# A change to a kernel

A Trainium2 kernel in raw Bass. Each change is traced through the code before it is run; then its result is given, and at the end why.

## The inputs

From the reference program:

~~~python
kernel_name = 'mk_flamingo_gated_d1_seqx_r4_47a221'
~~~

The reference program's inputs, by name, type and shape:

~~~text
x: float32 [8, 512, 256]
ctx_1024: float32 [8, 512, 256]
mask_Bx1x1xS2_ff0: float32 [8, 1, 1, 512]
g_xattn: float32 [1]
g_ffn: float32 [1]
L0_xattn_cq_w: float32 [256, 256]
L0_xattn_cq_b: float32 [256]
L0_xattn_ck_w: float32 [256, 256]
L0_xattn_ck_b: float32 [256]
L0_xattn_cv_w: float32 [256, 256]
L0_xattn_cv_b: float32 [256]
L0_xattn_co_w: float32 [256, 256]
L0_xattn_co_b: float32 [256]
L0_xattn_co_g: float32 [256]
L0_xattn_co_be: float32 [256]
L0_xattn_sq_w: float32 [256, 256]
L0_xattn_sq_b: float32 [256]
L0_xattn_sk_w: float32 [256, 256]
L0_xattn_sk_b: float32 [256]
L0_xattn_sv_w: float32 [256, 256]
L0_xattn_sv_b: float32 [256]
L0_xattn_so_w: float32 [256, 256]
L0_xattn_so_b: float32 [256]
L0_xattn_so_g: float32 [256]
L0_xattn_so_be: float32 [256]
L0_xattn_fi_w: float32 [256, 1024]
L0_xattn_fi_b: float32 [1024]
L0_xattn_fo_w: float32 [1024, 256]
L0_xattn_fo_b: float32 [256]
L0_xattn_fo_g: float32 [256]
L0_xattn_fo_be: float32 [256]
L0_ffn_rms_weight: float32 [256]
L0_ffn_gate_w: float32 [8, 256]
L0_ffn_w1: float32 [8, 896, 256]
L0_ffn_w2: float32 [8, 256, 896]
L0_ffn_w3: float32 [8, 896, 256]
~~~

## The kernel

This version passes the check below. Parts that the changes do not touch are left out, as marked.

~~~python
import concourse.bass as bass
from concourse import mybir
from contextlib import ExitStack
F32 = mybir.dt.float32
F32R = mybir.dt.float32r
BF16 = mybir.dt.bfloat16
U32 = mybir.dt.uint32
I32 = mybir.dt.int32
ALU = mybir.AluOpType
ACT = mybir.ActivationFunctionType
AX = mybir.AxisListType
P = 128
B, S, D = 8, 512, 256
H, DH = 16, 16
F = 1024
I = 896
NE = 8
QT = S // P
KD = D // P
KF = F // P
NP_ = H // 2
G = 4
# ... lines 23 to 28 left out
GT = 2
GR = GT * P
T = B * S
# ... lines 32 to 41 left out
MASK_ROW, MAX_ROW = 3 * DH, 3 * DH + 2
MAX_ROWS, SCORE_ROWS = MASK_ROW + 2, MAX_ROW + 2
STACKED = ((0, 1, 0), (0, 0, 1))
PERIOD_ITEMS = {0: [">k0"], 2: [">q0"], 4: ["<at3"], 6: ["<tb1"], 8: [">k1"], 10: ["<o0"],
                12: ["<o1"], 14: [">q1"], 16: ["at0"], 18: [">v0"], 20: [">v1"], 22: ["at1"],
                24: [">>in0"], 26: ["tb0"], 28: [">>in1"], 30: ["at2"]}
X_MOMENTS = {7: 0, 8: 1, 9: 2, 10: 3, 11: 4}
SUM_MOMENTS = {13: 0, 15: 1, 16: 2, 18: 3, 19: 4}
START_ITEMS = ["in0", "in1", "k0", "q0", "k1", "q1", "v0", "v1", ">in0", ">in1"]
START_MAXIMA = {"v1": range(0, 16), ">in1": range(16, LEAD)}
END_ITEMS = ["at3", "tb1", "o0", "o1"]
STAGED = ("in", "k", "q", "tb")
POOL_ITEMS = [">k0", ">q0", "<tb1", "max2", ">k1", ">>norm", "max3", ">q1", "<finish", ">max0",
              ">>ctx0", ">>ctx1", ">>in0", "tb0", ">>in1", ">>resid", ">max1"]
# ... lines 56 to 61 stand in the diff
def kind_of(name):
    name = name.strip("<>")
    return name[:-1] if name[-1].isdigit() else name
def present(name, before, after, after2):
    if name.startswith("<"):
        return bool(before)
    if name.startswith(">>"):
        if not after2:
            return False
        return after2[0] or kind_of(name) not in ("ctx", "norm")
    if name.startswith(">"):
        return bool(after)
    return True
def in_turn(slots, places):
# ... lines 76 to 96 left out
def split_products(hi_l, lo_l, hi_r, lo_r):
    return [(hi_l, hi_r), (hi_l, lo_r), (lo_l, hi_r)]
def attention_phase(nc, ctx, A, scratch):
    sb = lambda name, shape, dt=F32: ctx.enter_context(nc.sbuf_tensor(name, shape, dt))
    sem = lambda name: ctx.enter_context(nc.semaphore(name))
    ident = A["ident"]
    w_hi = sb("w_hi", [P, 8, KD, D], F32R)
    w_lo = sb("w_lo", [P, 8, KD, D], F32R)
    rows = {n: sb("row_" + n, [P, D]) for n in ATTN_ROWS}
    cols = sb("cols", [P, 6 * KD])
    col_of = lambda l, what, mt: cols[:, 6 * l + 2 * what + mt:6 * l + 2 * what + mt + 1]
    K, V, O = 1, 2, 3
    neg_half = sb("neg_half", [P, QT])
    kst = sb("kst", [P, 2, NP_, S], F32R)
    qst = sb("qst", [P, 2, NP_, S], F32R)
# ... lines 112 to 114 left out
    with nc.sbuf_tensor("w_raw", [P, 8, KD, D], F32) as w_raw, \
            nc.sbuf_tensor("v_bias", [P, 2 * KD, P], F32) as v_bias, \
            nc.sbuf_tensor("mask_raw", [B + 1, S], F32) as mask_raw, \
            nc.sbuf_tensor("mask_hi", [B + 1, S], F32R) as mask_hi, \
            nc.sbuf_tensor("mask_lo", [B + 1, S], F32R) as mask_lo, \
            nc.psum_tensor("folded", [P, 2, D], F32) as folded, \
# ... lines 121 to 142 left out
        def _(dve):
# ... lines 144 to 155 left out
            dve.scalar_tensor_tensor(mask_lo[:, :], mask_raw[:, :], 1 / SCALE,
                                     mask_hi[:, :].bitcast(F32), ALU.mult, ALU.subtract) \
# ... lines 158 to 165 left out
            for j in range(0, 8, 2):
                dve.wait_ge(hi_made, j + 1)
                dve.tensor_tensor(w_lo[:, j], w_raw[:, j], w_hi[:, j].bitcast(F32), ALU.subtract)
# ... lines 169 to 173 left out
        def _(pe):
            pe.wait_ge(spread, 2 * KD)
            for l in range(2):
                for k in range(KD):
                    ins = pe.matmul(folded[:, l], v_bias[:, KD * l + k], w_raw[:, 4 * l + O, k],
                                    start=k == 0, stop=k == KD - 1)
            ins.then_inc(fold_mm, 1)
        @block.gpsimd
        def _(pool):
# ... lines 183 to 186 left out
            for j in range(1, 8, 2):
                pool.wait_ge(hi_made, j + 1)
                pool.tensor_tensor(w_lo[:, j], w_raw[:, j], w_hi[:, j].bitcast(F32), ALU.subtract)
    parts = sb("parts", [P, 2, 2, S], F32R)
    staged = sb("staged", [P, STAGES, S])
    probs = A["spare"]
    a_hi = sb("a_hi", [P, KD, S], F32R)
    a_lo = sb("a_lo", [P, KD, S], F32R)
    ctx_hi = sb("ctx_hi", [P, KD, S], F32R)
    ctx_lo = sb("ctx_lo", [P, KD, S], F32R)
    c_hi = sb("c_hi", [P, KD, S], F32R)
    c_lo = sb("c_lo", [P, KD, S], F32R)
    x_tok = sb("x_tok", [P, KEPT, QT, D])
    ctx_t = sb("ctx_t", [P, KD, S])
    at_tok = sb("at_tok", [P, QT, P])
    sum_tok = sb("sum_tok", [P, QT, D])
    ev = sb("ev", [P, S])
# ... lines 204 to 210 left out
    ps = ctx.enter_context(nc.psum_tensor("ps", [P, 8, S], F32))
    SCORE, MAXIMA, OUT, MISC = 0, SCORE_BANKS, SCORE_BANKS + MAX_BANKS, SCORE_BANKS + MAX_BANKS + 1
# ... lines 213 to 230 left out
    o_mm, sum_made = sem("o_mm"), sem("sum_made")
# ... lines 232 to 265 left out
    with nc.Block() as block:
        @block.sync
        def _(sp):
            def load_x(u, cross, b):
                if u:
                    sp.wait_ge(x_in, 16 * u)
                if u >= KEPT:
                    sp.wait_ge(sum_made, 2 * (u - KEPT + 1))
# ... lines 274 to 281 left out
            def load_mask(u, par, cross, b):
# ... lines 283 to 289 left out
                for half in range(2):
                    row = BLOCK * half + MASK_ROW
                    sp.dma_start(kst[row:row + 2, par, :, :].bitcast(F32),
                                 src.to_broadcast([2, NP_, S])).then_inc(mask_in, 16)
# ... lines 294 to 384 left out
        def _(pool):
            def spread_row(name):
                return rows[name][:, :].unsqueeze(1).to_broadcast([P, QT, D])
# ... lines 388 to 392 left out
            def split(hi, lo, source, up, ups, hi_made, lo_made, count):
# ... lines 394 to 396 left out
                pool.tensor_tensor(lo, source, hi.bitcast(F32), ALU.subtract) \
                    .then_inc(lo_made, 1)
            def item(name, stage, u, cross, b):
# ... lines 400 to 429 left out
                elif kind == "norm":
                    root(0, x_var, x_root, b + 1)
                    for qt in range(QT):
                        x = x_tok[:, u % KEPT, qt]
                        pool.tensor_scalar(x, x, mv[:, 0, qt, 0:1], rstd[:, 0, qt:qt + 1],
                                           ALU.subtract, ALU.mult).then_inc(x_normed, 1)
# ... lines 436 to 440 left out
                elif kind == "finish":
                    root(1, t_var, t_root, u + 1)
                    for qt in range(QT):
                        pool.tensor_scalar(sum_tok[:, qt], sum_tok[:, qt], mv[:, 1, qt, 0:1],
                                           rstd[:, 1, qt:qt + 1], ALU.subtract, ALU.mult) \
# ... lines 446 to 483 left out
        def _(act):
            held = {}
            def up(ready, done, count, bank, stage, name, u, b, bias=None):
# ... lines 487 to 490 left out
                if bias is None:
                    act.activation(staged[:, stage], ps[:, bank], ACT.Copy).then_inc(done, 1)
                else:
                    act.activation(staged[:, stage], ps[:, bank], ACT.Identity, bias=bias) \
                        .then_inc(done, 1)
            def item(name, bank, stage, u, cross, b, par):
# ... lines 497 to 506 left out
                elif kind == "v":
                    act.wait_ge(v_mm, u * 2 + n + 1)
                    act.activation(vaug[:, par, 2 * n:2 * n + 2, :, 0:DH],
                                   ps[:, bank].rearrange("p (t h d) -> p t h d", t=2, d=DH),
                                   ACT.Copy).then_inc(v_made, 1)
# ... lines 512 to 518 left out
            def outputs(u, g):
                act.wait_ge(pv_mm, u * (NG * QT) + QT * g + QT)
                act.activation(ev[:, :], ps[:, OUT], ACT.Copy).then_inc(ev_made, 1)
# ... lines 522 to 526 left out
            def period(u, par, now, before, after, after2):
# ... lines 528 to 531 left out
                for s in range(SLOTS):
                    if s % 8 == 2 and (s > 8 or before):
                        outputs(u if s > 8 else u - 1, (s // 8 - 1) % NG)
                    for half in range(2):
# ... lines 536 to 539 left out
                        act.activation(probs[:, e % 8], ps[:, score_bank(e, par)], ACT.Exp,
# ... lines 541 to 554 left out
        def _(dve):
            def item(name, bank, u, cross, b, par):
                kind, n = kind_of(name), int(name[-1])
                bank += MISC
                if kind == "at":
                    dve.wait_ge(at_tr, u * NG + n + 1)
                    src = ps[:, bank].rearrange("p (q j d) -> p q j d", q=QT, j=G)
# ... lines 562 to 570 left out
                elif kind == "o":
# ... lines 572 to 576 left out
                    dve.tensor_tensor(sum_tok[:, 2 * n:2 * n + 2],
                                      ps[:, bank].rearrange("p (t d) -> p t d", t=2),
                                      x_tok[:, u % KEPT, 2 * n:2 * n + 2], ALU.add) \
                        .then_inc(sum_made, 1)
# ... lines 581 to 601 left out
            def sum_moments(step, u):
                if step == 0:
                    dve.wait_ge(sum_made, u * 2 + 2)
                    if u:
                        dve.wait_ge(t_aggr, u * QT)
                if step < QT:
                    spread(1, sum_tok, t_stats, step)
                else:
                    if u:
                        dve.wait_ge(t_normed, u * QT)
                    gather(1, t_stats, t_aggr, t_var, u)
            def reduce_max(u, m, par):
# ... lines 614 to 618 left out
                dve.tensor_reduce(nz[:, g % 2, place:place + 1], ps[:, max_bank(m, par)], AX.X,
# ... lines 620 to 636 left out
            def end(u, now):
# ... lines 638 to 640 left out
                for step in range(QT + 1):
                    sum_moments(step, u)
            def period(u, par, now, before, after, after2):
                banks = period_banks(before, after, after2)
                late = []
                for s in range(SLOTS):
# ... lines 647 to 655 left out
                    if before and s in SUM_MOMENTS:
                        sum_moments(SUM_MOMENTS[s], u - 1)
# ... lines 658 to 661 left out
        def _(pe):
            taken = {n: [] for n in range(MISC_BANKS)}
            def frees(name, u, b):
                kind, n = kind_of(name), int(name[-1])
                return {"in": lambda: (in_up, u * KD + n + 1),
# ... lines 667 to 671 left out
                        "o": lambda: (sum_made, u * 2 + n + 1)}[kind]()
            def turn(bank, src, mt):
                for qt in range(QT):
                    ins = pe.transpose(ps[:, bank, qt * P:(qt + 1) * P],
                                       src[:, qt, mt * P:(mt + 1) * P], ident[:, :])
                return ins
            def product(out, left, right):
                terms = [t for ls, rs in zip(left, right) for t in split_products(*ls, *rs)]
                for n, (l_, r_) in enumerate(terms):
                    ins = pe.matmul(out, l_, r_, start=n == 0, stop=n == len(terms) - 1)
                return ins
            def item(name, place, u, cross, b):
# ... lines 684 to 697 left out
                elif kind in ("k", "q"):
# ... lines 699 to 705 left out
                    product(ps[:, bank], [w("qk".index(kind), k, c) for k in range(KD)],
                            [(side[0][:, k], side[1][:, k]) for k in range(KD)]).then_inc(qk_mm, 1)
                elif kind == "v":
                    for t in range(2):
                        c = slice((2 * n + t) * P, (2 * n + t + 1) * P)
                        ins = product(ps[:, bank, t * D:(t + 1) * D],
                                      [(key_side[0][:, k, c], key_side[1][:, k, c]) for k in range(KD)],
                                      [w(V, k, slice(0, D)) for k in range(KD)])
                    ins.then_inc(v_mm, 1)
                elif kind == "at":
                    pe.wait_ge(ev_made, u * NG + n + 1)
                    for qt in range(QT):
                        ins = pe.transpose(ps[:, bank, qt * P:(qt + 1) * P],
                                           ev[:, qt * P:(qt + 1) * P], ident[:, :])
                    ins.then_inc(at_tr, 1)
# ... lines 721 to 723 left out
                elif kind == "o":
                    if n == 0:
                        pe.wait_ge(c_lo_made, u * KD + KD)
                    for t in range(2):
                        c = slice((2 * n + t) * P, (2 * n + t + 1) * P)
                        ins = product(ps[:, bank, t * D:(t + 1) * D],
                                      [(c_hi[:, k, c], c_lo[:, k, c]) for k in range(KD)],
                                      [w(O, k, slice(0, D)) for k in range(KD)])
                    ins.then_inc(o_mm, 1)
            def maximum(u, m, par):
# ... lines 734 to 745 left out
                pe.matmul(ps[:, max_bank(m, par)], queries[:, qt], kst[block, par, pair, :],
                          start=True, stop=True).then_inc(max_mm, 1)
            def score(u, e, par):
# ... lines 749 to 754 left out
                pe.matmul(ps[:, score_bank(e, par)], kst[block, par, pair, kt * P:(kt + 1) * P],
                          qst[block, par, pair, :], start=True, stop=True).then_inc(score_mm, 1)
            def values(u, g, kt, par):
# ... lines 758 to 763 left out
                for j in range(G):
                    ins = pe.matmul(ps[32 * j:32 * j + 32, OUT], vaug[:, par, kt, G * g + j],
                                    probs[:, (4 * kt + j) % 8], start=kt == 0, stop=kt == QT - 1,
                                    tile_position=(0, 32 * j))
                ins.then_inc(pv_mm, 1)
# ... lines 769 to 805 left out
def gelu_phase(nc, ctx, A, scratch):
    sb = lambda name, shape, dt=F32: ctx.enter_context(nc.sbuf_tensor(name, shape, dt))
    sem = lambda name: ctx.enter_context(nc.semaphore(name))
# ... lines 809 to 812 left out
    fo_hi = sb("fo_hi", [P, KF, D], F32R)
    fo_lo = sb("fo_lo", [P, KF, D], F32R)
    gate_hi = sb("gate_hi", [P, KD, NE], F32R)
    gate_lo = sb("gate_lo", [P, KD, NE], F32R)
    rows = {n: sb("row_" + n, [P, D]) for n in GELU_ROWS}
    fi_b = sb("fi_b", [P, KF])
    neg_half = sb("neg_half2", [P, 2 * QT])
    before = sb("before", [P, P], BF16)
    ones_sq = sb("ones_sq", [P, P], BF16)
    gate_raw = sb("gate_raw", [P, KD, NE])
    g_raw = sb("g_raw", [P, 2])
    fi_col = lambda mt: fi_b[:, mt:mt + 1]
    fi_raw, fo_raw = A["fi_raw"], A["fo_raw"]
    x2_tok = sb("x2_tok", [P, 3, QT, D])
    x_tok = sb("gx_tok", [P, 2, QT, D])
    s_tok = sb("s_tok", [P, QT, D])
    hn_tok = sb("hn_tok", [P, 2, QT, DX])
    a_hi = sb("g_hi", [P, 2, KD, S], F32R)
    a_lo = sb("g_lo", [P, 2, KD, S], F32R)
# ... lines 832 to 839 stand in the diff
    s_rstd = sb("s_rstd", [P, QT])
    y_var = sb("y_var", [P, 2, QT])
    y_rstd = sb("y_rstd", [P, 2, QT])
    coef = sb("coef", [P, 3, QT])
    settled = sb("g_settled", [P, 1])
    logits = sb("logits", [P, QT, NE])
    max8 = sb("max8", [P, QT, 8])
    idx8 = sb("idx8", [P, QT, 8], U32)
    onehot = sb("onehot", [P, 2, QT, NE])
    weighed = sb("weighed", [P, 2, QT, NE])
    place = sb("place", [P, QT, NE])
    chosen_f = sb("chosen_f", [P, QT, 2])
    slot_f = sb("slot_f", [P, 2 * QT])
    picks = sb("picks", [P, QT, NE], BF16)
    slot_now = sb("slot_now", [P, 2, 2 * QT], U32)
# ... lines 855 to 860 stand in the diff
        sem(n) for n in ("rows_in", "fi_hi_made", "fi_lo_made", "fo_hi_made", "fo_lo_made"))
    gate_hi_made, gate_lo_made, zeroed, ones_made, iota_made, tanh_made, scaled = (
        sem(n) for n in ("gate_hi_made", "gate_lo_made", "zeroed", "ones_made", "iota_made",
                         "tanh_made", "scaled"))
    x2_in = [sem(f"x2_in{k}") for k in range(3)]
    x_in = [sem("gx_in0"), sem("gx_in1")]
    tr_in, a_hi_made, a_lo_made = sem("g_tr_in"), sem("a_hi_made"), sem("a_lo_made")
    res_made, base_made = sem("g_res_made"), sem("base_made")
    fi_mm, gelu_made, in_hi_made, fo_mm, fo_done = (
        sem(n) for n in ("fi_mm", "gelu_made", "gin_hi_made", "fo_mm", "fo_done"))
    lo_pool, lo_dve = sem("lo_pool"), sem("lo_dve")
    sum_made = sem("g_sum_made")
    s_stats, s_aggr, s_var_made, s_root, gained, y_made = (
        sem(n) for n in ("s_stats", "s_aggr", "s_var_made", "s_root", "gained", "y_made"))
# ... lines 875 to 891 left out
    with nc.Block() as block:
        @block.sync
        def _(sp):
            def load_x2(b):
                if b >= 3:
                    sp.wait_ge(sum_made, (b - 2) * QT)
                sp.dma_start(x2_tok[:, b % 3], scratch["x2"][b]).then_inc(x2_in[b % 3], 16)
# ... lines 899 to 902 left out
            def store(b):
                sp.wait_ge(out_made, (b + 1) * QT)
                sp.dma_start(scratch["out"][b * S:(b + 1) * S, :].rearrange("(p q) d -> p q d", q=QT),
# ... lines 906 to 926 left out
        def _(pool):
            def row(name):
                return rows[name][:, :].unsqueeze(1).to_broadcast([P, QT, D])
            def residual(b):
                pool.wait_ge(x2_in[b % 3], loads(b, 3))
                pool.wait_ge(tr_in, b * KD + KD)
                pool.tensor_tensor(x2_tok[:, b % 3], x2_tok[:, b % 3], row("fo_b"), ALU.add) \
# ... lines 934 to 938 left out
            def s_root_of(b):
                pool.wait_ge(s_var_made, b + 1)
                pool.tensor_tensor(s_rstd[:, :], s_var[:, :], neg_half[:, 0:QT], ALU.pow) \
                    .then_inc(s_root, 1)
# ... lines 943 to 947 left out
            def scatter(b):
# ... lines 949 to 951 left out
                pool.iota(hn_tok[:, k, :, ROW], pattern=[[1, QT]], base=b * S, channel_multiplier=QT,
# ... lines 953 to 969 left out
            pool.tensor_scalar(first_row[:, :], experts[:, :], float(CAP), 0.0, ALU.mult, ALU.add) \
                .then_inc(iota_made, 1)
            pool.wait_ge(fo_hi_made, 1)
            pool.tensor_tensor(fo_lo[:, :, :], fo_raw[:, :, :], fo_hi[:, :, :].bitcast(F32),
                               ALU.subtract).then_inc(fo_lo_made, 1)
            pool.wait_ge(rows_in, 16 * n_rows)
            pool.wait_ge(tanh_made, 1)
            for n in ("fo_g", "fo_be"):
                pool.tensor_scalar(rows[n][:, :], rows[n][:, :], tanh_g[:, 0:1], 0.0, ALU.mult,
                                   ALU.add).then_inc(scaled, 1)
            pool.wait_ge(scaled, 2)
            def period(i, gelu, first, second, following):
                for s in range(KF):
                    if gelu and s == 1:
# ... lines 984 to 997 stand in the diff
            run(pool, period)
            for k in range(2):
                pool.wait_ge(scattered[k], scatters(B - 2 + k))
        @block.scalar
        def _(act):
            def high(dst, bank, done, ready, count, **scale):
                act.wait_ge(ready, count)
                act.activation(dst, ps[:, bank], ACT.Copy, **scale).then_inc(done, 1)
            def high_in(b, mt):
                high(a_hi[:, b % 2, mt], in_bank(b, mt), a_hi_made, tr_in, b * KD + mt + 1)
            def high_hn(b, mt):
                high(hn_hi[:, mt], BANK[f"hn{mt}"], hn_hi_made, tr_hn, b * KD + mt + 1,
                     scale=rms_col[:, mt:mt + 1])
            def output(b):
# ... lines 1012 to 1018 left out
            act.activation(fi_hi[:, :, :], fi_raw[:, :, :], ACT.Copy).then_inc(fi_hi_made, 1)
            high_in(0, 0)
            high_in(0, 1)
            act.wait_ge(rows_in, 16 * n_rows)
            act.activation(tanh_g[:, :], g_raw[:, :], ACT.Tanh).then_inc(tanh_made, 1)
            act.wait_ge(tanh_made, 1)
            act.activation(half_g[:, :], tanh_g[:, 1:2], ACT.Copy, scale=0.5)
            act.activation(gate_hi[:, :, :], gate_raw[:, :, :], ACT.Copy).then_inc(gate_hi_made, 1)
            def period(i, gelu, first, second, following):
                for s in range(KF):
                    if gelu:
                        act.wait_ge(fi_mm, i * KF + s + 1)
                        n, m = i * KF + s - 4, (s - 4) % KF
                        if n >= 0:
                            done = n // KF
                            if m in POOL_LO:
                                act.wait_ge(lo_pool, done * len(POOL_LO) + POOL_LO.index(m) + 1)
                            else:
                                act.wait_ge(lo_dve, done * len(DVE_LO) + DVE_LO.index(m) + 1)
# ... lines 1038 to 1057 stand in the diff
            def low_in(b, mt):
                dve.wait_ge(a_hi_made, b * KD + mt + 1)
                dve.tensor_tensor(a_lo[:, b % 2, mt], ps[:, in_bank(b, mt)],
                                  a_hi[:, b % 2, mt].bitcast(F32), ALU.subtract).then_inc(a_lo_made, 1)
            def low_hn(b, mt):
                dve.wait_ge(hn_hi_made, b * KD + mt + 1)
                dve.scalar_tensor_tensor(hn_lo[:, mt], ps[:, BANK[f"hn{mt}"]],
                                         rms_col[:, mt:mt + 1], hn_hi[:, mt].bitcast(F32),
# ... lines 1066 to 1080 stand in the diff
                    dve.wait_ge(made, b * QT + qt + 1)
                    dve.bn_stats(stats[:, n, qt], src[:, qt]).then_inc(in_stats, 1)
                dve.wait_ge(in_stats, (b + 1) * QT)
                dve.tensor_copy(settled[:, :], stats[:, n, 0, 0:1])
                for qt in range(QT):
                    dve.bn_aggr(mv[:, n, qt], stats[:, n, qt]).then_inc(in_aggr, 1)
                dve.wait_ge(in_aggr, (b + 1) * QT)
            def layer_moments(b):
                moments(0, s_tok, sum_made, s_stats, s_aggr, b)
                dve.tensor_scalar(s_var[:, :], mv[:, 0, :, 1], LN_EPS, None, ALU.add) \
                    .then_inc(s_var_made, 1)
                dve.wait_ge(scaled, 2)
                for qt in range(QT):
                    dve.scalar_tensor_tensor(s_tok[:, qt], s_tok[:, qt], mv[:, 0, qt, 0:1],
                                             rows["fo_g"][:, :], ALU.subtract, ALU.mult) \
                        .then_inc(gained, 1)
            def gated_sum(b):
                dve.wait_ge(s_root, b + 1)
                dve.wait_ge(base_made, b + 1)
                for qt in range(QT):
                    dve.wait_ge(gained, b * QT + qt + 1)
                    dve.scalar_tensor_tensor(x_tok[:, b % 2, qt], s_tok[:, qt], s_rstd[:, qt:qt + 1],
                                             x_tok[:, b % 2, qt], ALU.mult, ALU.add) \
                        .then_inc(y_made, 1)
            def sum_moments(b):
                moments(1, x_tok[:, b % 2], y_made, y_stats, y_aggr, b)
                dve.tensor_scalar(y_var[:, 0], mv[:, 1, :, 1], LN_EPS, None, ALU.add) \
                    .then_inc(y_var_made, 1)
                dve.tensor_scalar(y_var[:, 1], mv[:, 1, :, 1], 1.0 + RMS_EPS, RMS_EPS * LN_EPS,
                                  ALU.mult, ALU.add).then_inc(y_var_made, 1)
            def hidden(b):
                k = b % 2
                dve.wait_ge(y_root, b + 1)
                if b >= 2:
                    dve.wait_ge(scattered[b % 2], scatters(b - 2))
                for qt in range(QT):
                    dve.tensor_scalar(hn_tok[:, k, qt, 0:D], x_tok[:, k, qt], mv[:, 1, qt, 0:1],
                                      y_rstd[:, 1, qt:qt + 1], ALU.subtract, ALU.mult) \
                        .then_inc(hn_made, 1)
                if b:
                    dve.wait_ge(out_made, b * QT)
                dve.tensor_scalar(coef[:, 0], y_rstd[:, 0], tanh_g[:, 1:2], None, ALU.mult) \
                    .then_inc(coef_step, 1)
                dve.wait_ge(coef_step, 3 * b + 1)
                dve.scalar_tensor_tensor(coef[:, 1], coef[:, 0], -1.0, mv[:, 1, :, 0], ALU.mult,
                                         ALU.mult).then_inc(coef_step, 1)
                dve.tensor_scalar(coef[:, 2], coef[:, 0], 1.0, None, ALU.add).then_inc(coef_step, 1)
            def route_to_picks(b):
                k, n = b % 2, [0]
                def link(ins):
                    n[0] += 1
                    ins.then_inc(route, 1)
                def settle():
                    dve.wait_ge(route, b * ROUTE_STEPS + n[0])
                dve.wait_ge(lg_mm, b + 1)
                link(dve.tensor_copy(logits[:, :, :], ps[:, BANK["lg"], 0:QT * NE]
                                     .rearrange("p (q e) -> p q e", q=QT)))
                settle()
                dve.tensor_copy(settled[:, :], logits[:, 0, 0:1])
                for qt in range(QT):
                    link(dve.max(max8[:, qt], logits[:, qt]))
                settle()
                dve.tensor_copy(settled[:, :], max8[:, 0, 0:1])
                for qt in range(QT):
                    link(dve.max_index(idx8[:, qt], max8[:, qt], logits[:, qt]))
                settle()
                if b >= 2:
                    dve.wait_ge(scattered[b % 2], scatters(b - 2))
                link(dve.tensor_tensor(hn_tok[:, k, :, GAP], max8[:, :, 0], max8[:, :, 1],
                                       ALU.subtract))
                link(dve.tensor_copy(chosen_f[:, :, :], idx8[:, :, 0:2]))
                link(dve.tensor_copy(hn_tok[:, k, :, FIRST], idx8[:, :, 0]))
                link(dve.tensor_copy(running[:, 0], running[:, QT]))
                settle()
                for s in range(2):
                    link(dve.tensor_tensor(
                        onehot[:, s], experts[:, :].unsqueeze(1).to_broadcast([P, QT, NE]),
                        chosen_f[:, :, s].unsqueeze(2).to_broadcast([P, QT, NE]), ALU.is_equal))
                settle()
                dve.tensor_tensor(picks[:, :, :], onehot[:, 0], onehot[:, 1], ALU.add) \
                    .then_inc(picks_made, 1)
                return n[0]
            def route_to_slots(b, begun):
                n = [begun]
                def link(ins):
                    n[0] += 1
                    ins.then_inc(route, 1)
                    dve.wait_ge(route, b * ROUTE_STEPS + n[0])
                dve.wait_ge(rank_mm, b + 1)
                ranks = ps[:, BANK["rank"]]
                for qt in range(QT):
                    link(dve.tensor_tensor(running[:, qt + 1], ranks[:, (QT + qt) * NE:(QT + qt + 1) * NE],
                                           running[:, qt], ALU.add))
                link(dve.tensor_tensor(place[:, :, :],
                                       ranks[:, 0:QT * NE].rearrange("p (q e) -> p q e", q=QT),
                                       running[:, 0:QT], ALU.add))
                link(dve.tensor_tensor(place[:, :, :], place[:, :, :],
                                       first_row[:, :].unsqueeze(1).to_broadcast([P, QT, NE]),
                                       ALU.add))
                for s in range(2):
                    link(dve.tensor_tensor(weighed[:, s], onehot[:, s], place[:, :, :], ALU.mult))
                link(dve.tensor_reduce(slot_f[:, :], weighed[:, :, :, :].rearrange("p s q e -> p (s q) e"),
                                       AX.X, ALU.add))
                if b >= 2:
                    dve.wait_ge(scattered[b % 2], scatters(b - 2))
                dve.tensor_copy(slot_now[:, b % 2], slot_f[:, :]).then_inc(slots_made, 1)
                assert n[0] == ROUTE_STEPS, n[0]
            dve.memset(running[:, :, :], 0.0).then_inc(zeroed, 1)
            dve.wait_ge(A["gelu_weights_in"], 32)
            dve.tensor_copy(fo_hi[:, :, :], fo_raw[:, :, :]).then_inc(fo_hi_made, 1)
            dve.wait_ge(fi_hi_made, 1)
            dve.tensor_tensor(fi_lo[:, :, :], fi_raw[:, :, :], fi_hi[:, :, :].bitcast(F32),
                              ALU.subtract).then_inc(fi_lo_made, 1)
            low_in(0, 0)
            low_in(0, 1)
            dve.wait_ge(gate_hi_made, 1)
            dve.tensor_tensor(gate_lo[:, :, :], gate_raw[:, :, :], gate_hi[:, :, :].bitcast(F32),
                              ALU.subtract).then_inc(gate_lo_made, 1)
            dve.wait_ge(iota_made, 2)
            dve.wait_ge(zeroed, 1)
# ... lines 1201 to 1232 stand in the diff
            def turn(bank, src, mt):
                for qt in range(QT):
                    ins = pe.transpose(ps[:, bank, qt * P:(qt + 1) * P],
                                       src[:, qt, mt * P:(mt + 1) * P], ident[:, :])
                return ins
            def product(out, left, right):
                terms = [t for ls, rs in zip(left, right) for t in split_products(*ls, *rs)]
                for n, (l_, r_) in enumerate(terms):
                    ins = pe.matmul(out, l_, r_, start=n == 0, stop=n == len(terms) - 1)
                return ins
            def turn_in(b, mt):
                if mt == 0:
                    pe.wait_ge(x2_in[b % 3], loads(b, 3))
                if b:
                    pe.wait_ge(a_lo_made, b * KD + mt)
                turn(in_bank(b, mt), x2_tok[:, b % 3], mt).then_inc(tr_in, 1)
            def turn_hn(b, mt):
                if mt == 0:
                    pe.wait_ge(hn_made, b * QT + QT)
                    if b:
                        pe.wait_ge(slots_made, b)
                turn(BANK[f"hn{mt}"], hn_tok[:, b % 2, :, 0:D], mt).then_inc(tr_hn, 1)
            def second_product(b, mt):
                if b == 0 and mt == 0:
                    pe.wait_ge(fo_lo_made, 1)
                if mt in POOL_LO:
                    pe.wait_ge(lo_pool, b * len(POOL_LO) + POOL_LO.index(mt) + 1)
                else:
                    pe.wait_ge(lo_dve, b * len(DVE_LO) + DVE_LO.index(mt) + 1)
                for qt in range(QT):
# ... lines 1263 to 1272 stand in the diff
                if mt < KF - 1:
                    ins.then_inc(fo_mm, 1)
            for mt in range(KD):
                turn_in(0, mt)
            def period(i, gelu, first, second, following):
                for s in range(KF):
                    if gelu:
                        if s == 0:
                            pe.wait_ge(a_lo_made, i * KD + KD)
                            if i == 0:
                                pe.wait_ge(fi_lo_made, 1)
                        if i * KF + s >= 2:
                            pe.wait_ge(gelu_made, i * KF + s - 1)
                        c = slice(s * P, (s + 1) * P)
# ... lines 1287 to 1300 stand in the diff
                        pe.wait_ge(hn_lo_made, b * KD + KD)
                        for qt in range(QT):
                            c = slice(qt * P, (qt + 1) * P)
                            ins = product(ps[:, BANK["lg"], qt * NE:(qt + 1) * NE],
# ... lines 1305 to 1311 stand in the diff
                            pe.wait_ge(ones_made, 4)
                        pe.wait_ge(picks_made, i - 1)
                        flat = picks[:, :, :].rearrange("p q e -> p (q e)")
                        pe.matmul(ps[:, BANK["rank"], 0:QT * NE], before[:, :], flat, start=True,
# ... lines 1316 to 1322 stand in the diff
    sb = lambda name, shape, dt=F32: ctx.enter_context(nc.sbuf_tensor(name, shape, dt))
    sem = lambda name: ctx.enter_context(nc.semaphore(name))
    ident, experts, running = A["ident"], A["experts"], A["running"]
    table = sb("table", [P, 2, STEPS], I32)
    half_g, rms_col = A["half_g"], A["rms_col"]
    expert_of = sb("expert_of", [P, STEPS])
    w_raw = sb("we_raw", [P, 3, KD * I])
    raw_in = [sem(f"raw_in{c}") for c in range(3)]
    counts_i = sb("counts_i", [P, NE], I32)
    zeros = sb("zeros", [P, GT, DX])
    ps = ctx.enter_context(nc.psum_tensor("ps_e", [P, 8, 512], F32))
    with nc.sbuf_tensor("steps_f", [P, STEPS], F32) as steps_f, \
            nc.sbuf_tensor("firsts", [P, NE], F32) as firsts, \
            nc.sbuf_tensor("need", [P, NE], F32) as need, \
# ... lines 1337 to 1339 left out
            nc.sbuf_tensor("found", [P, 6, STEPS], F32) as found, \
# ... lines 1341 to 1351 left out
        def _(dve):
            n = [0]
            def step(ins):
                n[0] += 1
                ins.then_inc(chain_sem, 1)
# ... lines 1357 to 1378 left out
            expert, begun, spare, inside, row = (found[:, m] for m in range(5))
# ... lines 1380 to 1384 left out
            step(dve.tensor_reduce(begun, by_step, AX.X, ALU.add))
            step(dve.tensor_tensor(inside, steps_f[:, :], begun, ALU.subtract))
# ... lines 1387 to 1393 left out
        def _(sp):
# ... lines 1395 to 1401 left out
            sp.dma_start(scratch["out"][T:T + GR, :].rearrange("(t p) d -> p t d", p=P),
                         zeros[:, :, 0:D]).then_inc(padded, 16)
            sp.wait_ge(table_made, 1)
            first = sp.value_load(table[0:1, 0, 0:1], min_val=0, max_val=NE - 1)
            for c in range(3):
                sp.dma_start(w_raw[:, c], A["experts_w"][bass.ds(first, 1), c]
# ... lines 1408 to 1422 left out
    eo = sb("eo_sb", [P, 2, GT, D])
# ... lines 1424 to 1439 left out
    OUT_BANK, X_BANK = UPS, 7
# ... lines 1441 to 1443 left out
    with nc.Block() as block:
# ... lines 1445 to 1465 left out
        def _(dve):
            def lo_of_w(n, k, c):
                dve.wait_ge(whi_made, n * 3 + c + 1)
                dve.tensor_tensor(w_lo[:, k, c], w_raw[:, c], w_hi[:, k, c].bitcast(F32),
                                  ALU.subtract).then_inc(wlo_made, 1)
            def lo_of_x(n, k, mt):
                dve.wait_ge(xhi_made, n * 2 + 2)
                dve.scalar_tensor_tensor(x_lo[:, k, mt], ps[:, X_BANK, mt * GR:(mt + 1) * GR], rms_col[:, mt:mt + 1],
                                         x_hi[:, k, mt].bitcast(F32), ALU.mult, ALU.subtract) \
                    .then_inc(xlo_made, 1)
            def side(i, n, k):
# ... lines 1477 to 1483 left out
                dve.scalar_tensor_tensor(sided[:, 1], sided[:, 0], 2.0, x_raw[:, k, :, GAP],
                                         ALU.mult, ALU.subtract).then_inc(share_side, 1)
# ... lines 1486 to 1495 left out
            def body(i, k, last):
                n = i * 2 + k
                for it in range(KI):
# ... lines 1499 to 1503 left out
                    dve.tensor_tensor(u_f[:, q % UPS], ps[:, q % UPS, GR:2 * GR], silu[:, q % UPS],
# ... lines 1505 to 1518 left out
        def _(pool):
# ... lines 1520 to 1534 left out
            def body(i, k, last):
                n = i * 2 + k
                for it in range(KI):
                    q = n * KI + it
                    pool.wait_ge(uhi_made, q + 1)
                    pool.tensor_tensor(u_lo[:, it], u_f[:, q % UPS], u_hi[:, it].bitcast(F32),
                                       ALU.subtract).then_inc(ulo_made, 1)
# ... lines 1542 to 1553 left out
        def _(act):
            def hi_of_w(n, k, c):
# ... lines 1556 to 1560 left out
                act.activation(w_hi[:, k, c], w_raw[:, c], ACT.Copy).then_inc(whi_made, 1)
            def hi_of_x(n, k, mt):
                act.wait_ge(xt_mm, n * 2 + 2)
                act.activation(x_hi[:, k, mt], ps[:, X_BANK, mt * GR:(mt + 1) * GR], ACT.Copy, scale=rms_col[:, mt:mt + 1]) \
                    .then_inc(xhi_made, 1)
            def hi_of_u(n, k, it):
# ... lines 1567 to 1569 left out
                act.activation(u_hi[:, it], u_f[:, (n * KI + it) % UPS], ACT.Copy) \
# ... lines 1571 to 1577 left out
            def put_out(n, k):
# ... lines 1579 to 1582 left out
                for t in range(GT):
                    act.activation(eo[:, k, t], ps[:, OUT_BANK + GT * k + t, 0:D], ACT.Copy,
# ... lines 1585 to 1589 left out
            def body(i, k, last):
                n = i * 2 + k
                for it in range(KI):
# ... lines 1593 to 1596 left out
                    act.activation(silu[:, q % UPS], ps[:, q % UPS, 0:GR], ACT.Silu) \
# ... lines 1598 to 1612 left out
        def _(pe):
            def turn_rows(i, n, k, mt):
# ... lines 1615 to 1618 left out
                for t in range(GT):
                    ins = pe.transpose(ps[:, X_BANK, mt * GR + t * P:mt * GR + (t + 1) * P],
                                       x_raw[:, k, t, mt * P:(mt + 1) * P], ident[:, :])
                ins.then_inc(xt_mm, 1)
            def up(n, k, it):
# ... lines 1624 to 1626 left out
                for c in range(2):
# ... lines 1628 to 1630 left out
                    terms = [t for kt in range(KD)
                             for t in split_products(cut(w_hi, kt), cut(w_lo, kt),
                                                     x_hi[:, k, kt], x_lo[:, k, kt])]
                    for m, (left, right) in enumerate(terms):
                        ins = pe.matmul(ps[:, q % UPS, c * GR:(c + 1) * GR], left, right, start=m == 0,
                                        stop=m == len(terms) - 1)
                    ins.then_inc(up_mm, 1)
            def down(n, k, it):
# ... lines 1639 to 1643 left out
                w2 = slice(it * D, (it + 1) * D)
                for t in range(GT):
                    rows = slice(t * P, (t + 1) * P)
                    terms = split_products(u_hi[:, it, rows], u_lo[:, it, rows],
                                           w_hi[:, k, 2, w2], w_lo[:, k, 2, w2])
                    for m, (left, right) in enumerate(terms):
                        ins = pe.matmul(ps[:, OUT_BANK + GT * k + t, 0:D], left, right, start=it == 0 and m == 0,
                                        stop=it == KI - 1 and m == len(terms) - 1)
                ins.then_inc(down_kt, 1)
# ... lines 1653 to 1667 left out
def build(nc, A, out):
    with ExitStack() as ctx:
        sb = lambda name, shape, dt=F32: ctx.enter_context(nc.sbuf_tensor(name, shape, dt))
        A["ident"] = sb("ident", [P, P])
        A["spare"] = sb("spare", [P, 8, S])
        A["fi_raw"] = A["spare"][:, 0:4].rearrange("p (k a) n -> p k (a n)", k=KD)
        A["fo_raw"] = A["spare"][:, 4:8].rearrange("p k (a n) -> p (k a) n", n=D)
# ... lines 1675 to 1682 left out
        x2 = nc.dram_tensor("x2", [B, P, QT, D], F32).ap()
        x1 = nc.dram_tensor("x1", [B, P, QT, D], F32).ap()
        parts = nc.dram_tensor("parts_kept", [2, KD, 2, P, S], F32).ap()
        maxima = nc.dram_tensor("maxima", [2, 2, P, QT * 32], F32).ap()
        masks = nc.dram_tensor("masks", [2, B + 1, S], F32).ap()
# ... lines 1688 to 1703 left out
def kernel(**inputs):
# ... lines 1705 to 1717 left out
    tokens = lambda a: np.asarray(a).reshape(B, QT, P, D).transpose(0, 2, 1, 3)
    give("x", tokens(inputs["x"]))
    give("ctx", np.asarray(inputs["ctx_1024"]).transpose(0, 2, 1).reshape(B, KD, P, S)
         .transpose(0, 2, 1, 3))
    give("mask", np.asarray(inputs["mask_Bx1x1xS2_ff0"]).reshape(B, S))
# ... lines 1723 to 1734 left out
    give("fi_b", X["fi_b"].reshape(KF, P).T)
# ... lines 1736 to 1739 left out
    out = nc.dram_tensor("out", [T + GR, D], F32, kind="ExternalOutput").ap()
    build(nc, A, out)
    r = run_bass_kernel_spmd(nc, [arrays], core_ids=[0])
    return r.results[0]["out"][:T].reshape(B, P, QT, D).transpose(0, 2, 1, 3).reshape(B, S, D)
~~~

## The check

Each version is built for the chip and then run in the instruction-level simulator with its race detector on. The run must end, and the outputs must be finite and agree with the reference within bounds. A version can fail by a data race, a semaphore race, a deadlock, NaN or inf, wrong values, a read of memory that it has not written, or a refusal by the build. The simulator fills memory that was never written with NaN and refuses most reads of bytes that still belong to an earlier tile. The race detector takes semaphore waits and drains, with what follows from them, as order. Queue order serves between TensorE's matmuls and transposes, except in the row-tile case below; on another engine it does not order a compute instruction's write after an earlier compute instruction's read, whatever the distance. It also counts as data races, when nothing orders them, two engines on one PSUM bank and 32-partition quadrant, reads included; two matmuls from different row tiles of one tiling mode into one bank and quadrant; and two Pool instructions in which different Q7 cores both read or both write the same 16 partitions, the cores being counted from each operand's start partition. A wait on an engine's compute instruction covers its earlier compute instructions. Most reads of SBUF or PSUM bytes last written under another tensor's name are refused, padding included.

## Change 1, to the kernel above

~~~diff
--- before.py
+++ after.py
@@ -56,6 +56,7 @@
 STAGES, KEPT = 3, 4
 POOL_LO, DVE_LO = (3, 4), (0, 1, 2, 5, 6, 7)
 ROUTE_STEPS = 24
+FO_LAG = 4
 UPS, LAG = 3, 4
 DX = D + 3
 GAP, FIRST, ROW = D, D + 1, D + 2
@@ -832,8 +833,8 @@
     hn_hi = sb("hn_hi", [P, KD, S], F32R)
     hn_lo = sb("hn_lo", [P, KD, S], F32R)
     gelu_out = sb("gelu_out", [P, 4, S])
-    in_hi = sb("gelu_hi", [P, 4, S], F32R)
-    in_lo = sb("gelu_lo", [P, 4, S], F32R)
+    in_hi = sb("gelu_hi", [P, KF, S], F32R)
+    in_lo = sb("gelu_lo", [P, KF, S], F32R)
     stats = sb("g_stats", [P, 2, QT, 6])
     mv = sb("g_mv", [P, 2, QT, 2])
     s_var = sb("s_var", [P, QT])
@@ -855,6 +856,8 @@
     ps = ctx.enter_context(nc.psum_tensor("ps_g", [P, 8, S], F32))
     FI, FO = 0, 2
     BANK = {"hn0": 6, "hn1": 7, "lg": 6, "rank": 6}
+    def fo_bank(qt):
+        return ps[:, FO + qt, 0:D]
     def in_bank(b, mt):
         return 6 if b == 0 and mt else 7
     rows_in, fi_hi_made, fi_lo_made, fo_hi_made, fo_lo_made = (
@@ -984,14 +987,14 @@
                         residual(i)
                     if first and s == 2:
                         base(i - 1)
-                    if first and s == 3:
-                        s_root_of(i - 1)
                     if gelu and s in POOL_LO:
                         pool.wait_ge(in_hi_made, i * KF + s + 1)
-                        pool.tensor_tensor(in_lo[:, s % 4], gelu_out[:, s % 4],
-                                           in_hi[:, s % 4].bitcast(F32), ALU.subtract) \
+                        pool.tensor_tensor(in_lo[:, s], gelu_out[:, s % 4],
+                                           in_hi[:, s].bitcast(F32), ALU.subtract) \
                             .then_inc(lo_pool, 1)
-                    if first and s == 6:
+                    if first and s == 5:
+                        s_root_of(i - 1)
+                    if first and s == 7:
                         y_root_of(i - 1)
                     if second and s == 7:
                         scatter(i - 2)
@@ -1038,20 +1041,20 @@
                         act.activation(gelu_out[:, s % 4], ps[:, FI + s % 2], ACT.Gelu, bias=fi_col(s)) \
                             .then_inc(gelu_made, 1)
                         act.wait_ge(gelu_made, i * KF + s + 1)
-                        if n >= 0:
-                            if m == KF - 1:
-                                act.wait_ge(fo_done, QT * (n // KF + 1))
+                        if i:
+                            if s == KF - 1:
+                                act.wait_ge(fo_done, QT * i)
                             else:
-                                act.wait_ge(fo_mm, (KF - 1) * (n // KF) + m + 1)
-                        act.activation(in_hi[:, s % 4], gelu_out[:, s % 4], ACT.Copy) \
+                                act.wait_ge(fo_mm, (KF - 1) * (i - 1) + s + 1)
+                        act.activation(in_hi[:, s], gelu_out[:, s % 4], ACT.Copy) \
                             .then_inc(in_hi_made, 1)
                     if s == 1 and second:
                         for mt in range(KD):
                             high_hn(i - 2, mt)
                     if s == 2 and second:
                         output(i - 2)
-                    if s in (4, 6) and following:
-                        high_in(i + 1, (s - 4) // 2)
+                    if s in (3, 5) and following:
+                        high_in(i + 1, (s - 3) // 2)
             run(act, period)
         @block.vector
         def _(dve):
@@ -1066,15 +1069,15 @@
                                          ALU.mult, ALU.subtract).then_inc(hn_lo_made, 1)
             def low_slice(i, s):
                 dve.wait_ge(in_hi_made, i * KF + s + 1)
-                dve.tensor_tensor(in_lo[:, s % 4], gelu_out[:, s % 4],
-                                  in_hi[:, s % 4].bitcast(F32), ALU.subtract).then_inc(lo_dve, 1)
+                dve.tensor_tensor(in_lo[:, s], gelu_out[:, s % 4],
+                                  in_hi[:, s].bitcast(F32), ALU.subtract).then_inc(lo_dve, 1)
             def layer_sum(b):
                 dve.wait_ge(res_made, b + 1)
                 if b:
                     dve.wait_ge(y_made, b * QT)
                 for qt in range(QT):
                     dve.wait_ge(fo_done, b * QT + qt + 1)
-                    dve.tensor_tensor(s_tok[:, qt], ps[:, FO + qt, 0:D], x2_tok[:, b % 3, qt],
+                    dve.tensor_tensor(s_tok[:, qt], fo_bank(qt), x2_tok[:, b % 3, qt],
                                       ALU.add).then_inc(sum_made, 1)
             def moments(n, src, made, in_stats, in_aggr, b):
                 for qt in range(QT):
@@ -1201,32 +1204,29 @@
             begun = [0]
             def period(i, gelu, first, second, following):
                 for s in range(KF):
-                    if s == 2:
-                        if second:
-                            for mt in range(KD):
-                                low_hn(i - 2, mt)
+                    if gelu and s in DVE_LO:
+                        low_slice(i, s)
+                    if s == 1 and second:
+                        for mt in range(KD):
+                            low_hn(i - 2, mt)
+                    if s == 3:
                         if first:
                             layer_sum(i - 1)
-                    if s == 3 and first:
-                        layer_moments(i - 1)
-                    if s == 4:
-                        if second:
-                            begun[0] = route_to_picks(i - 2)
-                        if first:
-                            gated_sum(i - 1)
+                            layer_moments(i - 1)
                         if following:
                             low_in(i + 1, 0)
-                    if s == 5 and first:
-                        sum_moments(i - 1)
-                    if s == 6:
-                        if second:
-                            route_to_slots(i - 2, begun[0])
+                    if s == 4 and second:
+                        begun[0] = route_to_picks(i - 2)
+                    if s == 5:
                         if following:
                             low_in(i + 1, 1)
                         if first:
-                            hidden(i - 1)
-                    if gelu and s in DVE_LO:
-                        low_slice(i, s)
+                            gated_sum(i - 1)
+                            sum_moments(i - 1)
+                    if s == 6 and second:
+                        route_to_slots(i - 2, begun[0])
+                    if s == 7 and first:
+                        hidden(i - 1)
             run(dve, period)
         @block.tensor
         def _(pe):
@@ -1263,10 +1263,11 @@
                     if mt == 0 and b:
                         pe.wait_ge(sum_made, (b - 1) * QT + qt + 1)
                     c = slice(qt * P, (qt + 1) * P)
-                    terms = split_products(in_hi[:, mt % 4, c], in_lo[:, mt % 4, c], fo_hi[:, mt],
+                    terms = split_products(in_hi[:, mt, c], in_lo[:, mt, c], fo_hi[:, mt],
                                            fo_lo[:, mt])
                     for n, (left, right) in enumerate(terms):
-                        ins = pe.matmul(ps[:, FO + qt, 0:D], left, right, start=mt == 0 and n == 0,
+                        ins = pe.matmul(fo_bank(qt), left, right,
+                                        start=mt == 0 and n == 0,
                                         stop=mt == KF - 1 and n == len(terms) - 1)
                     if mt == KF - 1:
                         ins.then_inc(fo_done, 1)
@@ -1287,14 +1288,14 @@
                         product(ps[:, FI + s % 2], [(fi_hi[:, m, c], fi_lo[:, m, c]) for m in range(KD)],
                                 [(a_hi[:, i % 2, m], a_lo[:, i % 2, m]) for m in range(KD)]) \
                             .then_inc(fi_mm, 1)
-                    if s < 3 and first:
-                        second_product(i - 1, KF - 3 + s)
-                    if s >= 3 and gelu:
-                        second_product(i, s - 3)
+                    if s < FO_LAG and first:
+                        second_product(i - 1, KF - FO_LAG + s)
+                    if s >= FO_LAG and gelu:
+                        second_product(i, s - FO_LAG)
                     if s == 1 and second:
                         for mt in range(KD):
                             turn_hn(i - 2, mt)
-                    if s == 3 and second:
+                    if s == 2 and second:
                         b = i - 2
                         if b == 0:
                             pe.wait_ge(gate_lo_made, 1)
@@ -1305,7 +1306,7 @@
                                           [(hn_hi[:, m, c], hn_lo[:, m, c]) for m in range(KD)],
                                           [(gate_hi[:, m], gate_lo[:, m]) for m in range(KD)])
                         ins.then_inc(lg_mm, 1)
-                    if s == 4 and following:
+                    if s == 3 and following:
                         turn_in(i + 1, 0)
                     if s == 5 and second:
                         if i == 2:
@@ -1316,7 +1317,7 @@
                                   stop=True)
                         pe.matmul(ps[:, BANK["rank"], QT * NE:2 * QT * NE], ones_sq[:, :], flat,
                                   start=True, stop=True).then_inc(rank_mm, 1)
-                    if s == 6 and following:
+                    if s == 5 and following:
                         turn_in(i + 1, 1)
             run(pe, period)
 def expert_phase(nc, ctx, A, scratch):
~~~

### Trace

1. The diff, hunk by hunk.
- `FO_LAG = 4`: new constant, the old lag was 3.
- `in_hi`, `in_lo` grow from 4 to KF = 8 slots. `gelu_out` keeps 4.
- `fo_bank(qt)` names `ps[:, FO + qt, 0:D]`, banks 2 to 5, unchanged.
- Pool: `in_lo` and `in_hi` indexed by s. `s_root_of` moves 3→5, `y_root_of` 6→7.
- ACT: new `fo_mm`/`fo_done` counts guard `in_hi[:, s]`. `high_in` moves to s = 3, 5 (bank 7).
- DVE `low_slice`: new indices; `layer_sum`: `fo_bank(qt)`, unchanged.
- DVE period: `low_slice` goes first. `low_hn` s=1, `layer_sum` and `layer_moments` s=3, `low_in` s=3 and 5, `route_to_picks` s=4, `gated_sum` and `sum_moments` s=5, `route_to_slots` s=6, `hidden` s=7.
- PE `second_product`: slot mt.
- PE period: lag 4, logits (bank 6) at s=2, `turn_in` (bank 7) at s=3 and 5.

2. Space. Two tensors grow by 4 × 512 × 4 B each, 16 KiB per partition together. The printed tensors of this phase come to about 120 KiB with `spare`: `fo_hi`/`fo_lo` 16, `x2_tok` 12, `gx_tok` 8, `s_tok` 4, `hn_tok` 8, `g_hi`/`g_lo` 16, `hn_hi`/`hn_lo` 8, `gelu_out` 8, `in_hi`/`in_lo` 32, `spare` 16, which is 128 KiB. Lines 809 to 812 and the lifetime of the attention tensors are left out, so the total cannot be formed.

3. Does ACT overwrite `in_hi[:, s]` before PE has read it? Each batch increments `fo_mm` 7 times (mt 0 to 6) and `fo_done` 4 times.
- i=1, s=0 waits `fo_mm >= 1`, which is product (0,0).
- i=1, s=6 waits 7, product (0,6).
- i=1, s=7 waits `fo_done >= 4`.
- i=7, s=3 waits 6·7+4 = 46, product (6,3).
Each count is the product (i-1, s), the last reader of that slot. PE issues (i-1, s) at period i-1 step s+4 for s<4, and at period i step s-4 otherwise, always earlier than the ACT step. The `in_lo` writers wait on `in_hi_made` for (i,s), so they inherit this order. The earlier DVE or Pool read of `in_hi[:, s]` is covered because product (i-1,s) waited on `lo_dve`/`lo_pool`.

4. `gelu_out[:, s % 4]` keeps its guard, the wait on `lo_pool`/`lo_dve` for slice s-4. That writer had waited on `in_hi_made`, so ACT's own read is finished too. DVE still issues slices in the order 0, 1, 2, 5, 6, 7, matching `DVE_LO.index`.

5. Banks 2 to 5. Product (i-1,7) is at PE s=3 and `layer_sum(i-1)` waits on `fo_done` per qt at DVE s=3. Product (i,0) at PE s=4 waits `sum_made >= (i-1)*4+qt+1` before `start=True`. One accumulation group is open per bank, and reads and writes alternate.

6. Bank 7. The order in period i is hn1, then `turn_in(i+1,0)`, then `turn_in(i+1,1)`.
- `turn_in(i+1,1)` waits `a_lo_made >= 2(i+1)+1`, which is `low_in(i+1,0)`, itself after `high_in`.
- `turn_in(i+1,0)` at s=3 must follow `low_hn(i-2,1)`. PE waits `hn_lo_made >= b*KD+KD` at s=2, one step before.
- Does `turn_hn(i-1,1)` at s=1 of period i+1 follow `low_in(i+1,1)`? PE waits `a_lo_made >= (i+1)*KD+KD` at s=0 when `gelu`. Period 8 has no gelu, but it waits `hn_made` from `hidden(6)`, at DVE period 7 s=7, later than every `low_in`. Period 9 waits `hidden(7)` of period 8, which follows the `low_hn` of that period.
Bank 7 is ordered throughout.

7. Bank 6. hn0 waits `slots_made >= b`, after the rank reads. The logits wait `hn_lo_made`, covering `low_hn` and `high_hn`. The rank matmuls wait `picks_made >= i-1`, after the logits copy. Moving the logits one step earlier removes none of these waits.

8. `a_hi[:, (i+1)%2]` and `a_lo`: the last readers are the first-layer matmuls of batch i-1. `high_in` waits on `tr_in` from a later PE instruction, which covers them.

9. Can the new schedule deadlock? Middle period i, step by step.
- DVE s=0,1 need `in_hi_made`. ACT needs `lo_dve` for slices (i-1,5) to (i-1,7), made last period.
- `low_hn` at DVE s=1 needs `high_hn` at ACT s=1, then `turn_hn` at PE s=1, then `hidden(i-2)` of the last period. That needs `y_root_of` at Pool s=7, which precedes `scatter` there.
- PE s=1 product (i-1,5) needs only old slices.
- PE s=2 needs `gelu_made` for (i,0) and `low_hn`.
- DVE s=3 needs `fo_done` from PE s=3, which needs gelu (i,1), and `res_made` from the last period.
- `low_in(i+1,0)` needs ACT s=3, then `turn_in` at PE s=3, which waits `a_lo_made >= 2i+2`, made at DVE s=5 of period i-1.
- DVE s=4 needs `lg_mm` (PE s=2) and the scatter of batch i-4, issued in period i-2.
- DVE s=5: `low_slice(i,5)` needs ACT s=5, then `fi_mm` at PE s=5, after PE s=4 (`sum_made`, DVE s=3). ACT's `fo_mm` wait for (i-1,5) was met at PE s=1.
- `low_in(i+1,1)`: PE s=5 first waits `picks_made` (DVE s=4).
- `gated_sum` needs `s_root_of` at Pool s=5, after the Pool slices 3 and 4 and `s_var_made` (DVE s=3).
- ACT s=7 waits `lo_pool` for slice 3, and PE s=7 product (i,3) likewise. Both come before the blocking roots on Pool.
- Pool s=7 waits on `sum_moments` at DVE s=5.
Every printed wait points backward. The bodies of `base`, `output` and `y_root_of` are left out.

10. Write after read on DVE among moved blocks.
- `s_tok`: `layer_sum(b)` waits `y_made >= b*QT`.
- `layer_moments` now directly follows `layer_sum`; `moments` waits `sum_made` per qt.
- `sum_moments` directly follows `gated_sum` and waits `y_made`.
- `stats` and `mv[:, 0]`: their previous readers precede `y_made`, which was waited on.
- `s_var`: `gated_sum(b-1)` waited `s_root`. `s_rstd` is rewritten after `s_var_made`, which follows the `y_made` wait.
- `y_var`: `hidden(b-1)` waited `y_root`.

11. Is `mv[:, 1]` or `y_rstd` rewritten while `hidden(b-1)` still reads it? The rewrite in `sum_moments(b)` comes at s=5 of the next period. Before it, `layer_sum(b)` and `moments` wait on `sum_made`, a later DVE instruction than `hidden(b-1)`, which covers it. `y_rstd` follows through `y_var_made`. `coef` is guarded by `out_made >= b*QT`; `output(i-2)` at ACT s=2 precedes `hidden(i-1)` at s=7.

12. Routing buffers. `logits`, `max8`, `onehot` and `running` of batch b+1 are written after waits on later DVE increments (`route`, `sum_made`, or `in_aggr`) than the readers of batch b. In the last period the logits copy follows `lg_mm`, which follows `slots_made` through `turn_hn`. `picks` is read by PE before `rank_mm`, which DVE waited on. `hn_hi` is rewritten after `tr_hn`, later on PE than the logits.

13. Weighing. No printed wait is unmet, no count is off, and the arithmetic is unchanged. The riskiest new access is `turn_in(i+1, 0)` writing bank 7 at s=3, closed by `pe.wait_ge(hn_lo_made, b * KD + KD)` at s=2. The open items are the 16 KiB growth and the omitted Pool and ACT bodies. The forecast is a pass.

Verdict before the run: it passes the check (chance of passing: 77 in 100).

### Result

The version passed the check. It also gave the right result on a Trainium2 chip.

## Why change 1 passed

A near version failed with a data race:

~~~text
PsumBankConflict: PSUM bank conflict (core 0): PE WRITE(ps_g) and the earlier DVE READ(ps_g) both use PSUM bank 2, partitions 0-31, and nothing orders them: the earlier instruction is DVE instruction #1533 and engine PE is only synchronized with DVE instructions through #1530.
Prior Instruction I-18241 : DVE TensorTensor wait:S[fo_done]>=1 out=[dt.float32@s_tok_set:[[1024, 128], [1, 256]]] in=[dt.float32@ps_g_set+1024:[[4096, 128], [1, 256]], dt.float32@x2_tok_set:[[3072, 128], [1, 256]]] op=AluOpType.add  update:S[g_sum_made]++1
[cut]
~~~

From that version to this one:

~~~diff
--- before.py
+++ after.py
@@ -857,6 +857,6 @@
     FI, FO = 0, 2
     BANK = {"hn0": 6, "hn1": 7, "lg": 6, "rank": 6}
-    def fo_half(b, qt):
-        return ps[:, FO + qt, b % 2 * D:(b % 2 + 1) * D]
+    def fo_bank(qt):
+        return ps[:, FO + qt, 0:D]
     def in_bank(b, mt):
         return 6 if b == 0 and mt else 7
@@ -1078,5 +1078,5 @@
                 for qt in range(QT):
                     dve.wait_ge(fo_done, b * QT + qt + 1)
-                    dve.tensor_tensor(s_tok[:, qt], fo_half(b, qt), x2_tok[:, b % 3, qt],
+                    dve.tensor_tensor(s_tok[:, qt], fo_bank(qt), x2_tok[:, b % 3, qt],
                                       ALU.add).then_inc(sum_made, 1)
             def moments(n, src, made, in_stats, in_aggr, b):
@@ -1261,11 +1261,12 @@
                     pe.wait_ge(lo_dve, b * len(DVE_LO) + DVE_LO.index(mt) + 1)
                 for qt in range(QT):
-                    if mt == 0 and b >= 2:
-                        pe.wait_ge(sum_made, (b - 2) * QT + qt + 1)
+                    if mt == 0 and b:
+                        pe.wait_ge(sum_made, (b - 1) * QT + qt + 1)
                     c = slice(qt * P, (qt + 1) * P)
                     terms = split_products(in_hi[:, mt, c], in_lo[:, mt, c], fo_hi[:, mt],
                                            fo_lo[:, mt])
                     for n, (left, right) in enumerate(terms):
-                        ins = pe.matmul(fo_half(b, qt), left, right, start=mt == 0 and n == 0,
+                        ins = pe.matmul(fo_bank(qt), left, right,
+                                        start=mt == 0 and n == 0,
                                         stop=mt == KF - 1 and n == len(terms) - 1)
                     if mt == KF - 1:
~~~

The tightest place is banks 2 to 5 (`FO + qt`). DVE reads them in `layer_sum(i - 1)` at s = 3. With `FO_LAG = 4`, PE opens the next group there at s = 4. What orders the two is `pe.wait_ge(sum_made, (b - 1) * QT + qt + 1)` under `if mt == 0 and b:`. For b = 1, qt = 0 it waits for `sum_made` 1, the read of bank 2.

The near version alternated column halves with `fo_half` and waited only `if mt == 0 and b >= 2`, so batch 1 had no such wait. The message's DVE instruction I-18241 waits `fo_done>=1` and reads `ps_g_set+1024`. That is bank 2 (2 × 512), columns 0 to 255, so `layer_sum(0)` at qt = 0. The PE write is cut from the message. In the printed code only `second_product` writes bank 2, and its first write there after `fo_done` reaches 1 is the first matmul of `second_product(1, 0)`, into columns 256 to 511.

The rule comes from the message and from the Trainium skill, "PSUM — Partial Sum Buffer", which agree. Two engines on one bank and 32-partition quadrant collide even at disjoint columns, so the guard must be per bank, not per address. The near version on a chip: not run.

The trace in hindsight. Step 5 decided it, with the `sum_made` wait. Step 13 ranked bank 7 riskiest; the near run failed on bank 2.

False steps:
- Step 2, "about 120 KiB": its list sums to 128.
- Step 9, "DVE s=0,1 … `lo_dve` for slices (i-1,5) to (i-1,7)": ACT s=0 waits `lo_pool` for slice 4, and s=1 waits `lo_dve` for slice 5.
- Step 11, "`layer_sum(b)` and `moments` wait on `sum_made`": `layer_sum` increments it; `moments` waits.

Steps 2 and 9 rested on left-out lines (allocations, `base`, `output`, `y_root_of`). The pass settles the 16 KiB growth and the deadlock doubt.

To carry over. When a change moves the step at which PE opens a new accumulation group, check that its first matmul waits for the previous VectorE read of that PSUM bank, from the second batch on. Splitting one bank into column halves does not replace that wait.
